# Graph-attention kernel: weight staging moved to another prologue buffer, low weight half computed inside the first step, y matmul groups kept whole and rescheduled, later lags and row order

A Trainium2 kernel in raw Bass, reviewed for correctness before it was run.

## The reference

~~~python
import numpy as np
import jax
import jax.numpy as jnp
def _softmax(x, axis=-1):
    return jax.nn.softmax(x, axis=axis)
def _gelu(x):
    return jax.nn.gelu(x, approximate=True)
def _silu(x):
    return jax.nn.silu(x)
def _sigmoid(x):
    return jax.nn.sigmoid(x)
def _layernorm(x, axis=-1, eps=1e-5):
    m = jnp.mean(x, axis=axis, keepdims=True)
    v = jnp.var(x, axis=axis, keepdims=True)
    return (x - m) / jnp.sqrt(v + eps)
def _scatter_add(tgt, idx, src, axis=0):
    return tgt.at[idx].add(src)
def _segment_sum(src, seg, n):
    return jax.ops.segment_sum(src, seg, n)
kernel_name = 'mk_adj_resnorm_d1_adj_512_c69fc3'
def setup_inputs(seed: int = 0):
    np.random.seed(seed)
    _w = jnp.asarray
    def _rec_inputs():
        import jax
        import jax.numpy as jnp
        _gk = jax.random.key(seed)
        x = -0.0002928 + 1 * jax.random.normal(jax.random.fold_in(_gk, 1), (8, 2048, 512), jnp.float32)
        _w = (1.0 + jnp.arange(2048, dtype=jnp.float32)) ** -0.5
        _w = _w / _w.mean()
        _pij = jnp.clip(0.00390625 * _w[:, None] * _w[None, :], 0.0, 1.0)
        _a = jax.random.uniform(jax.random.fold_in(_gk, 2), (8, 2048, 2048)) < _pij
        adj = _a.astype(jnp.int32)
        return x, adj
    x, adj = _rec_inputs()
    def _L0_gnn_setup():
        import jax, jax.numpy as jnp
        import numpy as np
        ALPHA = 0.2
        K_NUM = 16
        NEG_INF = -9000000000000000.0
        key = jax.random.key(seed)
        k1, k2, k3, k4 = jax.random.split(key, 4)
        B, N, F_in, F_out = (4, 2048, 512, 512)
        h = jax.random.normal(k1, (B, N, F_in), dtype=jnp.float32)
        adj = jax.random.randint(k2, (B, N, N), 0, 2, dtype=jnp.int32)
        def xavier(k, shape, gain=1.414):
            fan_in, fan_out = (shape[0], shape[1])
            bound = gain * np.sqrt(6.0 / (fan_in + fan_out))
            return jax.random.uniform(k, shape, jnp.float32, -bound, bound)
        W = xavier(k3, (F_in, F_out))
        a = xavier(k4, (2 * F_out, 1))
        return {'h': h, 'adj': adj, 'W': W, 'a': a}
    _L0_gnn_all = _L0_gnn_setup()
    _L0_gnn_in = {k: v for k, v in _L0_gnn_all.items() if k in ('W', 'a', )}
    del _L0_gnn_all
    return {
        "x": x,
        "adj": adj,
        "L0_gnn_W": _L0_gnn_in["W"],
        "L0_gnn_a": _L0_gnn_in["a"],
    }
def reference(x, adj, L0_gnn_W, L0_gnn_a):
    import jax
    import jax.numpy as jnp
    def _L0_gnn_ref(h, adj, W, a):
        import jax, jax.numpy as jnp
        import numpy as np
        ALPHA = 0.2
        K_NUM = 16
        NEG_INF = -9000000000000000.0
        F_out = W.shape[1]
        Wh = jnp.einsum('bnf,fo->bno', h, W)
        a1, a2 = (a[:F_out, 0], a[F_out:, 0])
        e_src = Wh @ a1
        e_dst = Wh @ a2
        e = e_src[:, :, None] + e_dst[:, None, :]
        e = jnp.where(e > 0, e, ALPHA * e)
        e = jnp.where(adj > 0, e, NEG_INF)
        attention = jax.nn.softmax(e, axis=2)
        topk_vals = jax.lax.top_k(attention, K_NUM)[0]
        kth = topk_vals[:, :, -1:]
        attention = jnp.where(attention < kth, 0.0, attention)
        h_prime = jnp.einsum('bij,bjo->bio', attention, Wh)
        return jax.nn.elu(h_prime)
    x = _layernorm(x + _L0_gnn_ref(x, adj, L0_gnn_W, L0_gnn_a), axis=-1)
    return x
_drawn_inputs = setup_inputs
def setup_inputs(seed=0):
    import zlib
    import numpy as np
    out = dict(_drawn_inputs(seed))
    spreads = {}
    factors = {}
    for name, (base, spread) in spreads.items():
        noise = np.random.default_rng([zlib.crc32(name.encode()), seed]).standard_normal(out[name].shape)
        drawn = base * np.exp(spread * noise) if base else spread * noise
        out[name] = jnp.asarray(drawn.astype(out[name].dtype))
    for name, factor in factors.items():
        out[name] = (out[name] * factor).astype(out[name].dtype)
    return out
~~~

## The kernel before

This version passed the check below.

Parts that the change does not touch are left out, as marked.

~~~python
import math
from contextlib import ExitStack
import concourse.bass as bass
from concourse import mybir
P = 128
FP32 = mybir.dt.float32
FP16 = mybir.dt.float16
I32 = mybir.dt.int32
ALU = mybir.AluOpType
ACT = mybir.ActivationFunctionType
AX = mybir.AxisListType
LRELU_SLOPE = 0.2
LN_EPS = 1e-5
TOP_K = 16
D_SCALE = 2.0 ** -60
NO_NEIGHBOUR = -0.25
FAR = -1.0e30
TOP_EXP = 14
E_LOG_SCALE = TOP_EXP * math.log(2.0)
Y_SCALE = 2.0 ** -25
EXP_MASK = 0x7F800000
EXP_ONE = 1 << 23
LAG_SELECT = 1
LAG_SPLIT = 2
LAG_COPY = 3
LAG_Y = 7
LAG_ELU = 12
LAG_STATS = 13
LAG_STORE = 14
def gat_kernel(nc, x, adj, w, a, out, d_scratch, wa_scratch):
    B, N, F = x.shape
    T = N // P
    CT = 4
    FT = F // P
    HT = T // 2
    NTILE = B * T
    CW = CT * P
    assert FT == CT and N % CW == 0
    x_rows = x.rearrange("b n f -> (b n) f")
    adj_rows = adj.rearrange("b i j -> (b i) j")
    out_rows = out.rearrange("b n f -> (b n) f")
    x_feat = x.rearrange("b (t p) (k f) -> b k p t f", p=P, k=FT)
    w_tiles = w.rearrange("(t p) n -> p t n", p=P)
    a_rows = a.rearrange("(k n) u -> u k n", k=2)
    ctx = ExitStack()
    with ctx:
        def sb(name, shape, dt):
            return ctx.enter_context(nc.sbuf_tensor(name, shape, dt))
        def pb(name, shape, dt):
            return ctx.enter_context(nc.psum_tensor(name, shape, dt))
        def sem(name):
            return ctx.enter_context(nc.semaphore(name))
# ... lines 53 to 133 left out
        SELECTION = 3
# ... lines 135 to 139 left out
        var_eps_ready, norm_bias_ready = sem("var_eps_ready"), sem("norm_bias_ready")
        w_hi_done = sem("w_hi_done")
        relu_ready, exp_ready, degree_ready = sem("relu_ready"), sem("exp_ready"), sem("degree_ready")
        hi_copied = sem("hi_copied")
# ... lines 144 to 155 left out
        transposed = sem("transposed")
        y_done = sem("y_done")
        h_done = sem("h_done")
        x_first = [et_hi[:, i // 2, (i % 2) * HT:(i % 2 + 1) * HT, :].rearrange("p t n -> p (t n)").bitcast(FP32)
                   .rearrange("p (t f) -> p t f", t=FT) for i in range(FT)]
        block = ctx.enter_context(nc.Block())
        def wait_apart(engine, semaphore, count):
            engine.wait_ge(semaphore, count)
            engine.nop(nofuse=True)
        SPREAD, FIRST = 3, 4
        ROW = [next(r for r in range(T) if (r * SPREAD + FIRST) % T == t) for t in range(T)]
        def rows_of(b, t):
            return bass.ds((b * T + (t - t % T) + ROW[t % T]) * P, P)
        def stored_count(g, t, lag):
            return 16 * ((g - lag - (t - lag) % 4) // 4 + 1)
        dot_tiles, at = [], 0
        for t in range(T):
            n = 0 if t >= 13 else (2 if t % 4 == 3 else 1)
            dot_tiles.append(list(range(at, at + n)))
            at += n
        assert at == T
        DOTS_DONE = 13
        X_SPLIT_AT = 4
        def walk(engine, step, drain):
            for t in range(T):
                step(0, t, lambda lag, t=t: t >= lag, True)
            with engine.Fori(1, B - 1) as b:
                for t in range(T):
                    step(b, t, lambda lag: True, True)
            for t in range(T):
                step(B - 1, t, lambda lag: True, False)
            for t in range(drain):
                step(B, t, lambda lag, t=t: t < lag, False)
        @block.sync
        def _(sp):
            def load_adj(b, t):
                sp.dma_start(adj_t[:, :], adj_rows[rows_of(b, t), :]).then_inc(adj_in, 16)
            def load_x_dot(b, t, n):
                if not isinstance(n, int) or n >= T + 2:
                    sp.wait_ge(s_dot_done, n - 1)
                    sp.wait_ge(x_abs_done, n - 1)
                sp.dma_start(x_dot[:, t % 2, :], x_rows[bass.ds((b * T + t) * P, P), :]).then_inc(x_dot_in[t % 2], 16)
            sp.dma_start(e_t[:, 0, :].rearrange("p (t n) -> p t n", t=FT), w_tiles).then_inc(w_in, 16)
            sp.dma_start(e_t[:, 1, 0:2 * F].rearrange("p (k n) -> p k n", k=2),
                         a_rows.to_broadcast([P, 2, F])).then_inc(a_in, 16)
            def load_x_first(i):
                sp.dma_start(x_first[i], x_rows[i * FT * P:(i + 1) * FT * P, :]
                             .rearrange("(t p) f -> p t f", p=P)).then_inc(x_first_in[i], 16)
            for i in range(2):
                load_x_first(i)
            sp.wait_ge(w_dot_done, 2 * FT)
            with nc.allow_non_contiguous_dma(reason="1024 words once"):
                for k in range(2):
                    sp.dma_start(wa_scratch[k, :].rearrange("(t p) -> p t", p=P),
                                 wa_col[:, k, :]).then_inc(wa_out, 16)
            sp.wait_ge(wa_out, 32)
            sp.dma_start(wa_row[:, :, :], wa_scratch.rearrange("(u k) n -> u k n", u=1)
                         .to_broadcast([P, 2, F])).then_inc(wa_in, 16)
            for i in range(2, FT):
                load_x_first(i)
            load_adj(0, 0)
            def exchange_d_out(b):
                sp.wait_ge(d_dot_done, (b + 1) * T)
                with nc.allow_non_contiguous_dma(reason="2048 words a batch"):
                    sp.dma_start(d_scratch[bass.ds(b, 1), :].rearrange("u (t p) -> p (u t)", p=P),
                                 d_next[:, :]).then_inc(d_out, 16)
            def exchange_d_in(b):
                sp.wait_ge(d_out, 16 * (b + 1))
                if not isinstance(b, int) or b:
                    sp.wait_ge(x_lo_done, b * FT * 2)
                sp.dma_start(x_stage[:, :, :, :].rearrange("p h t f -> p (h t f)"), d_scratch[bass.ds(b, 1), :].to_broadcast([P, N])).then_inc(d_row_in, 16)
            exchange_d_out(0)
            exchange_d_in(0)
            def step(b, t, has, more):
# ... lines 230 to 232 left out
                if has(0) and (more or t < T - 1):
                    sp.wait_ge(v_ready, g + 1)
                    load_adj(b, t + 1)
                if has(0):
                    if not more and t == T - 1:
                        sp.wait_ge(v_ready, g + 1)
                    sp.wait_ge(degree_ready, g + 1)
                    with nc.allow_non_contiguous_dma(reason="128 words"):
                        sp.dma_start(degree_row[:, t % 2, :],
# ... lines 242 to 249 left out
                if has(LAG_ELU - 1):
                    j = g - (LAG_ELU - 1)
                    cj = t - (LAG_ELU - 1)
                    if has(LAG_ELU + 1):
                        sp.wait_ge(res_added, j - 1)
                    sp.dma_start(res_t[:, cj % 2, :], x_rows[rows_of(b, cj), :]).then_inc(res_in[cj % 2], 16)
                if has(0):
                    k = t + 1 - X_SPLIT_AT
                    if 0 <= k < FT:
                        if k == 0:
                            sp.wait_ge(d_row_ready, b + 1)
                        for h in range(2):
                            if k or not isinstance(b, int) or b:
                                sp.wait_ge(x_lo_done, (b * FT + k) * 2 - 1 + h)
                            sp.dma_start(x_stage[:, h, :, :], x_feat[bass.ds(b, 1), k, :, h * HT:(h + 1) * HT, :]
                                         .rearrange("u p t f -> (u p) t f")).then_inc(x_stage_in[h], 16)
                if has(LAG_STORE):
                    j = g - LAG_STORE
                    slot = (t - LAG_STORE) % 4
                    sp.wait_ge(normed, j + 1)
                    sp.dma_start(out_rows[rows_of(b, t - LAG_STORE), :], ex_t[:, slot, :]).then_inc(stored[slot], 16)
            walk(sp, step, LAG_STORE)
            for slot in range(4):
                sp.wait_ge(stored[slot], 16 * (NTILE // 4))
        @block.vector
        def _(dve):
            def exponent_scale(exp_tile, max_ap, max_ready, max_count, exp_done, count, done):
                dve.wait_ge(max_ready, max_count)
                nc.vector.tensor_scalar(exp_tile[:, 0:1], max_ap.bitcast(I32), EXP_MASK, None,
                                        ALU.bitwise_and).then_inc(exp_done, 1)
                dve.wait_ge(exp_done, count + 1)
                nc.vector.tensor_scalar(exp_tile[:, 0:1], exp_tile[:, 0:1], float((TOP_EXP + 1) * EXP_ONE), None,
                                        ALU.max).then_inc(exp_done, 1)
                dve.wait_ge(exp_done, count + 2)
                nc.vector.tensor_scalar(exp_tile[:, 2:3], exp_tile[:, 0:1], float(-TOP_EXP * EXP_ONE), None,
                                        ALU.add).then_inc(exp_done, 1)
                nc.vector.tensor_scalar(exp_tile[:, 1:2], exp_tile[:, 0:1], -1.0,
                                        float((254 + TOP_EXP) * EXP_ONE), ALU.mult, ALU.add).then_inc(done, 1)
            w_f = e_t[:, 0, :].rearrange("p (t n) -> p t n", t=FT)
            a_f = e_t[:, 1, 0:2 * F].rearrange("p (k n) -> p k n", k=2)
            dve.wait_ge(w_in, 16)
            dve.wait_ge(a_in, 16)
            for k, factor in enumerate((-1.0, D_SCALE)):
                for t in range(FT):
                    if k or t:
                        dve.wait_ge(w_dot_done, k * FT + t)
                    nc.vector.scalar_tensor_tensor(out=dot_junk[:, :], in0=w_f[:, t, :], scalar=factor,
                                                   in1=a_f[:, k, :], op0=ALU.mult, op1=ALU.mult,
                                                   accum_out=wa_col[:, k, t:t + 1]).then_inc(w_dot_done, 1)
            nc.vector.tensor_reduce(w_max[:, 0:1], e_t[:, 0, :], axis=AX.X, op=ALU.max,
                                    apply_absolute_value=True).then_inc(w_max_done, 1)
            def dots(b, i):
                slot = i % 2
                dve.wait_ge(x_dot_in[slot], 16 * ((b - 1) * (T // 2) + i // 2 + 1))
                dve.wait_ge(s_dot_done, b * T + i)
                nc.vector.scalar_tensor_tensor(out=dot_junk[:, :], in0=x_dot[:, slot, :], scalar=1.0,
                                               in1=wa_row[:, 1, :], op0=ALU.mult, op1=ALU.mult,
                                               accum_out=d_next[:, i:i + 1]).then_inc(d_dot_done, 1)
                dve.wait_ge(d_dot_done, b * T + i + 1)
                nc.vector.scalar_tensor_tensor(out=dot_junk[:, :], in0=x_dot[:, slot, :], scalar=1.0,
                                               in1=wa_row[:, 0, :], op0=ALU.mult, op1=ALU.mult,
                                               accum_out=neg_s_next[:, i:i + 1]).then_inc(s_dot_done, 1)
            def reduce_x_max(b):
                dve.wait_ge(x_abs_done, (b + 1) * T)
                nc.vector.tensor_reduce(x_max[:, 0:1], xsum_next[:, :], axis=AX.X,
                                        op=ALU.max).then_inc(x_red_done, 1)
            exponent_scale(w_exp, w_max[:, 1:2], w_max_all, 1, w_exp_done, 0, w_exp_done)
            dve.wait_ge(wa_in, 16)
            for i in range(T):
                if i:
                    dve.wait_ge(d_dot_done, i)
                dve.wait_ge(x_first_in[i // FT], 16)
                nc.vector.scalar_tensor_tensor(out=dot_junk[:, :], in0=x_first[i // FT][:, i % FT, :], scalar=1.0,
                                               in1=wa_row[:, 1, :], op0=ALU.mult, op1=ALU.mult,
                                               accum_out=d_next[:, i:i + 1]).then_inc(d_dot_done, 1)
            dve.wait_ge(w_hi_done, 1)
            nc.vector.scalar_tensor_tensor(out=w_lo[:, :, :].rearrange("p t n -> p (t n)"), in0=e_t[:, 0, :],
                                           scalar=w_exp[:, 1:2].bitcast(FP32),
                                           in1=w_hi[:, :, :].rearrange("p t n -> p (t n)"),
                                           op0=ALU.mult, op1=ALU.subtract).then_inc(w_lo_done, 1)
            dve.wait_ge(d_dot_done, T)
            for i in range(T):
                if i:
                    dve.wait_ge(s_dot_done, i)
                nc.vector.scalar_tensor_tensor(out=dot_junk[:, :], in0=x_first[i // FT][:, i % FT, :], scalar=1.0,
                                               in1=wa_row[:, 0, :], op0=ALU.mult, op1=ALU.mult,
                                               accum_out=neg_s_next[:, i:i + 1]).then_inc(s_dot_done, 1)
            reduce_x_max(0)
            def step(b, t, has, more):
                g = b * T + t
                slot = t % 2
                last = (t - 1) % 2
                if has(0):
                    if t == 0:
# ... lines 344 to 346 left out
                        nc.vector.tensor_copy(neg_s[:, :], neg_s_next[:, :])
                        nc.vector.tensor_scalar(s_relu[:, :], neg_s_next[:, :], -4.0 * D_SCALE, None, ALU.mult)
                        nc.vector.tensor_scalar(s_off[:, :], neg_s_next[:, :], -LRELU_SLOPE, E_LOG_SCALE,
                                                ALU.mult, ALU.add).then_inc(s_ready, 1)
                    if t == 0:
                        dve.wait_ge(d_row_ready, b + 1)
# ... lines 353 to 355 left out
                    nc.vector.scalar_tensor_tensor(out=v_t[:, slot, :], in0=adj_t[:, :], scalar=0.5,
                                                   in1=d_row[:, :], op0=ALU.subtract,
                                                   op1=ALU.min).then_inc(v_ready, 1)
                    wait_apart(dve, v_ready, g + 1)
                    nc.vector.max(top[:, slot, 0:8], v_t[:, slot, :]).then_inc(top8_ready, 1)
                    dve.wait_ge(top8_ready, g + 1)
                    nc.vector.tensor_scalar(row_scale[:, slot, 0:1], top[:, slot, 0:1], NO_NEIGHBOUR, -1.0 / D_SCALE,
                                            ALU.is_ge, ALU.mult)
                    nc.vector.tensor_scalar(row_scale[:, slot, 1:2], top[:, slot, 0:1], NO_NEIGHBOUR,
                                            LRELU_SLOPE / D_SCALE, ALU.is_ge,
                                            ALU.mult).then_inc(row_scale_ready, 1)
                if has(0):
                    dve.wait_ge(row_scale_ready, g + 1)
                    if t == 0:
                        dve.wait_ge(s_ready, b + 1)
                    nc.vector.scalar_tensor_tensor(out=neg_z[:, slot:slot + 1], in0=top[:, slot, 0:1],
                                                   scalar=row_scale[:, slot, 0:1], in1=neg_s[:, ROW[t]:ROW[t] + 1],
                                                   op0=ALU.mult, op1=ALU.add).then_inc(neg_z_ready, 1)
                if has(LAG_STORE):
                    i = g - LAG_STORE
                    ni = t - LAG_STORE
                    dve.wait_ge(rstd_ready, i + 1)
                    if has(LAG_STORE + 2):
                        dve.wait_ge(normed, i - 1)
                    nc.vector.scalar_tensor_tensor(out=norm_bias[:, ni % 2:ni % 2 + 1],
                                                   in0=mean_var[:, ni % 2, 0:1], scalar=-1.0,
                                                   in1=rstd[:, ni % 2:ni % 2 + 1], op0=ALU.mult,
                                                   op1=ALU.mult).then_inc(norm_bias_ready, 1)
                if has(LAG_STATS):
                    j = g - LAG_STATS
# ... lines 386 to 390 left out
                if has(0):
                    dve.wait_ge(neg_z_ready, g + 1)
                    nc.vector.scalar_tensor_tensor(out=neg_m[:, slot:slot + 1], in0=neg_z[:, slot:slot + 1],
                                                   scalar=LRELU_SLOPE, in1=neg_z[:, slot:slot + 1],
                                                   op0=ALU.mult, op1=ALU.min).then_inc(neg_m_ready, 1)
                if has(LAG_STATS):
                    dve.wait_ge(u_ready, j + 1)
# ... lines 398 to 401 left out
                if has(0):
                    dve.wait_ge(neg_m_ready, g + 1)
                    nc.vector.tensor_tensor(exp_bias[:, slot:slot + 1], s_off[:, ROW[t]:ROW[t] + 1],
                                            neg_m[:, slot:slot + 1], ALU.add).then_inc(bias_ready, 1)
                if has(0) and t == 1:
                    exponent_scale(x_exp, x_max[:, 1:2], x_max_all, b + 1, x_exp_done, 3 * b, x_scale_ready)
                if has(LAG_STATS):
# ... lines 409 to 411 left out
                if has(LAG_COPY):
# ... lines 413 to 415 left out
                    dve.wait_ge(transposed, 2 * c + 2)
                    if has(LAG_COPY + 2 * CT) and tc % CT == 0:
                        dve.wait_ge(y_done, c - CT)
                    nc.vector.tensor_copy(et_lo[:, chunk, :, col:col + P],
                                          tr_ps[1][:, :, :]).then_inc(lo_copied, 1)
                if has(LAG_SELECT):
                    dve.wait_ge(degree_row_in[last], 16 * ((g - 1 - last) // 2 + 1))
                    nc.vector.tensor_reduce(degree_max[:, 0:1], degree_row[:, last, :], axis=AX.X,
                                            op=ALU.max).then_inc(degree_max_ready, 1)
                    dve.wait_ge(degree_max_ready, g)
                    nc.vector.tensor_scalar(crowded[:, 0:1], degree_max[:, 0:1], TOP_K + 0.5,
                                            None, ALU.is_gt).then_inc(crowded_ready, 1)
                    dve.wait_ge(exp_ready, g)
                    nc.vector.reciprocal(z_inv[:, last:last + 1], z_sum[:, last:last + 1]).then_inc(z_inv_ready, 1)
                    wait_apart(dve, crowded_ready, g)
                    with dve.If(dve.value_load(crowded[0:1, 0:1], min_val=0, max_val=1)):
                        rest = rest_t[:, :]
                        nc.vector.match_replace(out=rest, in_to_replace=top[:, last, 0:8],
                                                in_values=v_t[:, last, :], imm_value=FAR)
                        nc.vector.tensor_scalar(thr_base[:, 0:1], top[:, last, 0:1], NO_NEIGHBOUR, FAR,
                                                ALU.is_lt, ALU.mult).then_inc(selection, 1)
                        wait_apart(dve, selection, SELECTION * (g - 1) + 1)
                        nc.vector.max(top[:, last, 8:16], rest).then_inc(selection, 1)
                        dve.wait_ge(selection, SELECTION * (g - 1) + 2)
                        nc.vector.scalar_tensor_tensor(out=thr[:, 0:1], in0=top[:, last, 15:16],
                                                       scalar=NO_NEIGHBOUR, in1=thr_base[:, 0:1],
                                                       op0=ALU.max, op1=ALU.add).then_inc(selection, 1)
                        dve.wait_ge(selection, SELECTION * g)
                        nc.vector.scalar_tensor_tensor(out=e_t[:, last, :], in0=v_t[:, last, :],
                                                       scalar=thr[:, 0:1], in1=e_t[:, last, :],
                                                       op0=ALU.is_ge, op1=ALU.mult)
                    with dve.Else():
                        dve.sem_inc(selection, SELECTION)
                if has(0) and t == 1:
                    dve.wait_ge(x_exp_done, 3 * b + 3)
                    nc.vector.tensor_scalar(unscale[:, :], x_exp[:, 2:3].bitcast(FP32),
                                            w_exp[:, 2:3].bitcast(FP32), 1.0 / Y_SCALE,
                                            ALU.mult, ALU.mult).then_inc(unscale_ready, 1)
                    dve.wait_ge(unscale_ready, b + 1)
                if has(LAG_SELECT):
                    dve.wait_ge(z_inv_ready, g)
                    nc.vector.tensor_scalar(h_scale[:, (t - 1) % T:(t - 1) % T + 1], z_inv[:, last:last + 1],
                                            unscale[:, 0:1], None, ALU.mult).then_inc(h_scale_ready, 1)
                if has(0) and more:
                    for i in dot_tiles[t]:
                        dots(b + 1, i)
                if has(0) and more and t == DOTS_DONE:
                    reduce_x_max(b + 1)
                if has(0) and 0 <= t - X_SPLIT_AT < FT:
                    k = t - X_SPLIT_AT
                    for h in range(2):
                        dve.wait_ge(x_hi_done, (b * FT + k) * 2 + h + 1)
                        nc.vector.scalar_tensor_tensor(out=x_lo[:, h * HT:(h + 1) * HT, k * P:(k + 1) * P],
                                                       in0=x_stage[:, h, :, :], scalar=x_exp[:, 1:2].bitcast(FP32),
                                                       in1=x_hi[:, h * HT:(h + 1) * HT, k * P:(k + 1) * P],
                                                       op0=ALU.mult, op1=ALU.subtract).then_inc(x_lo_done, 1)
            walk(dve, step, LAG_STORE)
        @block.scalar
        def _(act):
            act.wait_ge(w_in, 16)
            act.wait_ge(w_exp_done, 4)
            nc.scalar.activation(w_hi[:, :, :].rearrange("p t n -> p (t n)"), e_t[:, 0, :], ACT.Copy,
                                 scale=w_exp[:, 1:2].bitcast(FP32)).then_inc(w_hi_done, 1)
            def take_degrees(b, t):
                slot = t % 2
                act.wait_ge(adj_in, 16 * (b * T + t + 1))
                if t >= 2 or not isinstance(b, int) or b:
                    act.wait_ge(degree_row_in[slot], 16 * (b * (T // 2) + t // 2))
                nc.scalar.activation(adj_t[:, :], adj_t[:, :], ACT.Relu,
                                     accum_out=degree[:, slot:slot + 1]).then_inc(degree_ready, 1)
            def abs_sums(n, i, x_tile, x_in, count):
                act.wait_ge(x_in, count)
                if not isinstance(n, int) or n:
                    act.wait_ge(x_abs_done, n)
                nc.scalar.activation(abs_junk[:, :], x_tile, ACT.Abs,
                                     accum_out=xsum_next[:, i:i + 1]).then_inc(x_abs_done, 1)
            def copy_d_row(b):
                act.wait_ge(d_row_in, 16 * (b + 1))
                nc.scalar.activation(d_row[:, :], x_stage[:, :, :, :].rearrange("p h t f -> p (h t f)"),
                                     ACT.Copy).then_inc(d_row_ready, 1)
            for i in range(T):
                abs_sums(i, i, x_first[i // FT][:, i % FT, :], x_first_in[i // FT], 16)
            take_degrees(0, 0)
            copy_d_row(0)
            def step(b, t, has, more):
                g = b * T + t
                slot = t % 2
                if has(LAG_SPLIT):
                    f = g - LAG_SPLIT
                    act.wait_ge(h_scale_ready, f + 1)
                    if has(LAG_SPLIT + 1):
                        act.wait_ge(transposed, 2 * f - 1)
                        act.wait_ge(e_lo_done, f)
                    nc.scalar.activation(e_hi[:, :], e_t[:, slot, :], ACT.Copy).then_inc(e_hi_done, 1)
                if has(LAG_COPY):
                    c = g - LAG_COPY
# ... lines 512 to 514 left out
                    if has(LAG_COPY + 2 * CT) and tc % CT == 0:
                        act.wait_ge(y_done, c - CT)
                    nc.scalar.activation(et_hi[:, chunk, :, col:col + P], tr_ps[0][:, :, :],
                                         ACT.Copy).then_inc(hi_copied, 1)
                if has(LAG_Y):
                    q = g - LAG_Y
                    tq = t - LAG_Y
                    act.wait_ge(y_done, q + 1)
                    if has(LAG_Y + 2):
                        act.wait_ge(y_lo_done, q - 1)
                    nc.scalar.activation(y_f[:, tq % 2, :], y_ps[tq % 2][:, :], ACT.Copy, scale=Y_SCALE)
                    if has(LAG_Y + 2 * CT) and tq % CT == 0:
                        act.wait_ge(h_done, q - CT)
                    nc.scalar.activation(y_hi[:, (tq // CT) % 2, tq % CT, :], y_ps[tq % 2][:, :], ACT.Copy,
                                         scale=Y_SCALE).then_inc(y_copied, 1)
                if has(1):
                    act.wait_ge(bias_ready, g)
                    act.wait_ge(l_ready, g)
                    nc.scalar.activation(e_t[:, 1 - slot, :], e_t[:, 1 - slot, :], ACT.Exp,
                                         bias=exp_bias[:, 1 - slot:2 - slot], scale=row_scale[:, 1 - slot, 1:2],
                                         accum_out=z_sum[:, 1 - slot:2 - slot]).then_inc(exp_ready, 1)
                if has(0):
                    act.wait_ge(v_ready, g + 1)
                    if t == 0:
                        act.wait_ge(s_ready, b + 1)
                    if has(2):
                        act.wait_ge(e_lo_done, g - 1)
                    else:
                        act.wait_ge(w_lo_done, 1)
                    nc.scalar.activation(e_t[:, slot, :], v_t[:, slot, :], ACT.Relu,
                                         bias=s_relu[:, ROW[t]:ROW[t] + 1], scale=4.0).then_inc(relu_ready, 1)
                if has(0) and more and t == T - 1:
                    copy_d_row(b + 1)
                if has(LAG_ELU):
                    j = g - LAG_ELU
                    tj = t - LAG_ELU
                    act.wait_ge(h_done, j + 1)
                    act.wait_ge(h_scale_ready, j + 1)
# ... lines 553 to 560 left out
                if has(LAG_STORE):
# ... lines 562 to 564 left out
                    nc.scalar.activation(ex_t[:, ni, :], ex_t[:, ni, :], ACT.Identity, bias=norm_bias[:, ni % 2:ni % 2 + 1],
                                         scale=rstd[:, ni % 2:ni % 2 + 1]).then_inc(normed, 1)
                if has(0) and (more or t < T - 1):
                    take_degrees(b, t + 1)
                if has(0) and more:
                    for i in dot_tiles[t]:
                        abs_sums((b + 1) * T + i, i, x_dot[:, i % 2, :], x_dot_in[i % 2],
                                 16 * (b * (T // 2) + i // 2 + 1))
                if has(0) and X_SPLIT_AT <= t < X_SPLIT_AT + FT:
# ... lines 574 to 576 left out
                    if has(T):
                        act.wait_ge(y_done, (b - 1) * T + T - CT + k + 1)
                    for h in range(2):
                        act.wait_ge(x_stage_in[h], 16 * (b * FT + k + 1))
                        nc.scalar.activation(x_hi[:, h * HT:(h + 1) * HT, k * P:(k + 1) * P], x_stage[:, h, :, :],
                                             ACT.Copy, scale=x_exp[:, 1:2].bitcast(FP32)).then_inc(x_hi_done, 1)
            walk(act, step, LAG_STORE)
        @block.gpsimd
        def _(pool):
# ... lines 586 to 600 left out
            def step(b, t, has, more):
                g = b * T + t
                if has(LAG_SPLIT):
# ... lines 604 to 607 left out
                    nc.gpsimd.tensor_tensor(e_lo[:, :], e_t[:, t % 2, :], e_hi[:, :],
                                            ALU.subtract).then_inc(e_lo_done, 1)
                if has(LAG_Y):
                    q = g - LAG_Y
                    tq = t - LAG_Y
                    pool.wait_ge(y_copied, q + 1)
                    nc.gpsimd.tensor_tensor(y_lo[:, (tq // CT) % 2, tq % CT, :], y_f[:, tq % 2, :],
                                            y_hi[:, (tq // CT) % 2, tq % CT, :], ALU.subtract).then_inc(y_lo_done, 1)
                if has(0):
                    pool.wait_ge(relu_ready, g + 1)
                    nc.gpsimd.tensor_tensor(e_t[:, t % 2, :], v_t[:, t % 2, :], e_t[:, t % 2, :], ALU.add).then_inc(l_ready, 1)
                if has(LAG_ELU):
                    i = g - LAG_ELU
# ... lines 621 to 625 left out
                if has(LAG_STATS):
# ... lines 627 to 631 left out
                    nc.gpsimd.tensor_tensor(rstd[:, tj % 2:tj % 2 + 1], mean_var[:, tj % 2, 1:2],
                                            minus_half[:, :], ALU.pow).then_inc(rstd_ready, 1)
                if has(0) and more and t == DOTS_DONE + 1:
                    all_max(b + 1)
            walk(pool, step, LAG_STATS)
        @block.tensor
        def _(pe):
            def transpose_tile(f, first):
                for h, (part, ready, copied) in enumerate(((e_hi, e_hi_done, hi_copied), (e_lo, e_lo_done, lo_copied))):
                    pe.wait_ge(ready, f + 1)
                    if not first:
                        pe.wait_ge(copied, f)
                    for c in range(T):
                        last = nc.tensor.transpose(tr_ps[h][:, c, :], part[:, c * P:(c + 1) * P], ident[:, :])
                    last.then_inc(transposed, 1)
            def y_part(q, tq, b, first_two, first_half):
                k, chunk = tq % CT, (tq // CT) % 2
                if k == 0 and first_half:
                    pe.wait_ge(hi_copied, q + CT)
                    pe.wait_ge(lo_copied, q + CT)
                pe.wait_ge(x_lo_done, 2 * (b * FT + k + 1))
                if not first_two and first_half:
                    pe.wait_ge(y_copied, q - 1)
                for c in range(HT) if first_half else range(HT, T):
                    xh, xl = x_hi[:, c, k * P:(k + 1) * P], x_lo[:, c, k * P:(k + 1) * P]
                    eh, el = et_hi[:, chunk, c, :], et_lo[:, chunk, c, :]
                    acc = y_ps[tq % 2][:, :]
                    nc.tensor.matmul(acc, xh, eh, start=(c == 0), stop=False)
                    nc.tensor.matmul(acc, xh, el, start=False, stop=False)
                    last = nc.tensor.matmul(acc, xl, eh, start=False, stop=(c == T - 1))
                if not first_half:
                    last.then_inc(y_done, 1)
            def h_tile(j, tj, first_two):
                k, chunk = tj % CT, (tj // CT) % 2
                if k == 0:
                    pe.wait_ge(y_lo_done, j + CT)
                if not first_two:
                    pe.wait_ge(elu_parts_ready, j - 1)
                for c in range(FT):
                    yh, yl = y_hi[:, chunk, c, k * P:(k + 1) * P], y_lo[:, chunk, c, k * P:(k + 1) * P]
                    acc = h_ps[tj % 2][:, :]
                    nc.tensor.matmul(acc, yh, w_hi[:, c, :], start=(c == 0), stop=False)
                    nc.tensor.matmul(acc, yh, w_lo[:, c, :], start=False, stop=False)
                    last = nc.tensor.matmul(acc, yl, w_hi[:, c, :], start=False, stop=(c == FT - 1))
                last.then_inc(h_done, 1)
            pe.wait_ge(ident_ready, 1)
            pe.wait_ge(w_lo_done, 1)
            for f in range(CT):
                transpose_tile(f, f == 0)
            U = 2 * CT
            def eight(u, lo=0, hi=0):
                for t in range(U):
                    g = u * U + t
                    y_part(g, t, g // T, bool(lo) and t < 2, True)
                    if not (hi and t >= U - CT):
                        transpose_tile(g + CT, False)
                    y_part(g, t, g // T, bool(lo) and t < 2, False)
                    if not (lo and t < CT):
                        h_tile(g - CT, t - CT, bool(lo) and t - CT < 2)
            eight(0, lo=1)
            with pe.Fori(1, NTILE // U - 1) as u:
                eight(u)
            eight(NTILE // U - 1, hi=1)
            for t in range(CT):
                h_tile(NTILE - CT + t, U - CT + t, False)
def kernel(**inputs):
    import numpy as np
    import concourse.bacc as bacc
    from concourse.bass_utils import run_bass_kernel_spmd
    nc = bacc.Bacc("TRN2", target_bir_lowering=False, num_devices=1, dynamic_dma_scratch_size=128)
    arrays, args = {}, []
    for name in ("x", "adj", "L0_gnn_W", "L0_gnn_a"):
        arr = np.ascontiguousarray(inputs[name])
        arrays[f"in_{name}"] = arr
        args.append(nc.dram_tensor(f"in_{name}", arr.shape, mybir.dt.from_np(arr.dtype), kind="ExternalInput").ap())
    B, N, F = inputs["x"].shape
    args.append(nc.dram_tensor("out_0", (B, N, F), FP32, kind="ExternalOutput").ap())
    args.append(nc.dram_tensor("d_scratch", (B, N), FP32, kind="Internal").ap())
    args.append(nc.dram_tensor("wa_scratch", (2, F), FP32, kind="Internal").ap())
# ... lines 711 to 714 left out
~~~

## The change

The change shortens the serial start of the kernel. W is staged in `rest_t` instead of `e_t` slot 0, so the first relu no longer waits for `w_lo`, and `w_lo` is computed during step 0 because only the h matmuls need it. On TensorE each y group now runs as one uninterrupted accumulation placed after the next tile's transpose, except the very first group. `LAG_Y`, `X_SPLIT_AT` and `FIRST` each move by one, so evacuation, x splitting and crowded row tiles match the later y groups.

~~~diff
--- before.py
+++ after.py
@@ -22,9 +22,9 @@
 EXP_ONE = 1 << 23
 LAG_SELECT = 1
 LAG_SPLIT = 2
 LAG_COPY = 3
-LAG_Y = 7
+LAG_Y = 8
 LAG_ELU = 12
 LAG_STATS = 13
 LAG_STORE = 14
 def gat_kernel(nc, x, adj, w, a, out, d_scratch, wa_scratch):
@@ -161,9 +161,9 @@
         block = ctx.enter_context(nc.Block())
         def wait_apart(engine, semaphore, count):
             engine.wait_ge(semaphore, count)
             engine.nop(nofuse=True)
-        SPREAD, FIRST = 3, 4
+        SPREAD, FIRST = 3, 5
         ROW = [next(r for r in range(T) if (r * SPREAD + FIRST) % T == t) for t in range(T)]
         def rows_of(b, t):
             return bass.ds((b * T + (t - t % T) + ROW[t % T]) * P, P)
         def stored_count(g, t, lag):
@@ -174,9 +174,9 @@
             dot_tiles.append(list(range(at, at + n)))
             at += n
         assert at == T
         DOTS_DONE = 13
-        X_SPLIT_AT = 4
+        X_SPLIT_AT = 5
         def walk(engine, step, drain):
             for t in range(T):
                 step(0, t, lambda lag, t=t: t >= lag, True)
             with engine.Fori(1, B - 1) as b:
@@ -194,9 +194,9 @@
                 if not isinstance(n, int) or n >= T + 2:
                     sp.wait_ge(s_dot_done, n - 1)
                     sp.wait_ge(x_abs_done, n - 1)
                 sp.dma_start(x_dot[:, t % 2, :], x_rows[bass.ds((b * T + t) * P, P), :]).then_inc(x_dot_in[t % 2], 16)
-            sp.dma_start(e_t[:, 0, :].rearrange("p (t n) -> p t n", t=FT), w_tiles).then_inc(w_in, 16)
+            sp.dma_start(rest_t[:, :].rearrange("p (t n) -> p t n", t=FT), w_tiles).then_inc(w_in, 16)
             sp.dma_start(e_t[:, 1, 0:2 * F].rearrange("p (k n) -> p k n", k=2),
                          a_rows.to_broadcast([P, 2, F])).then_inc(a_in, 16)
             def load_x_first(i):
                 sp.dma_start(x_first[i], x_rows[i * FT * P:(i + 1) * FT * P, :]
@@ -284,9 +284,9 @@
                 nc.vector.tensor_scalar(exp_tile[:, 2:3], exp_tile[:, 0:1], float(-TOP_EXP * EXP_ONE), None,
                                         ALU.add).then_inc(exp_done, 1)
                 nc.vector.tensor_scalar(exp_tile[:, 1:2], exp_tile[:, 0:1], -1.0,
                                         float((254 + TOP_EXP) * EXP_ONE), ALU.mult, ALU.add).then_inc(done, 1)
-            w_f = e_t[:, 0, :].rearrange("p (t n) -> p t n", t=FT)
+            w_f = rest_t[:, :].rearrange("p (t n) -> p t n", t=FT)
             a_f = e_t[:, 1, 0:2 * F].rearrange("p (k n) -> p k n", k=2)
             dve.wait_ge(w_in, 16)
             dve.wait_ge(a_in, 16)
             for k, factor in enumerate((-1.0, D_SCALE)):
@@ -295,9 +295,9 @@
                         dve.wait_ge(w_dot_done, k * FT + t)
                     nc.vector.scalar_tensor_tensor(out=dot_junk[:, :], in0=w_f[:, t, :], scalar=factor,
                                                    in1=a_f[:, k, :], op0=ALU.mult, op1=ALU.mult,
                                                    accum_out=wa_col[:, k, t:t + 1]).then_inc(w_dot_done, 1)
-            nc.vector.tensor_reduce(w_max[:, 0:1], e_t[:, 0, :], axis=AX.X, op=ALU.max,
+            nc.vector.tensor_reduce(w_max[:, 0:1], rest_t[:, :], axis=AX.X, op=ALU.max,
                                     apply_absolute_value=True).then_inc(w_max_done, 1)
             def dots(b, i):
                 slot = i % 2
                 dve.wait_ge(x_dot_in[slot], 16 * ((b - 1) * (T // 2) + i // 2 + 1))
@@ -321,13 +321,8 @@
                 dve.wait_ge(x_first_in[i // FT], 16)
                 nc.vector.scalar_tensor_tensor(out=dot_junk[:, :], in0=x_first[i // FT][:, i % FT, :], scalar=1.0,
                                                in1=wa_row[:, 1, :], op0=ALU.mult, op1=ALU.mult,
                                                accum_out=d_next[:, i:i + 1]).then_inc(d_dot_done, 1)
-            dve.wait_ge(w_hi_done, 1)
-            nc.vector.scalar_tensor_tensor(out=w_lo[:, :, :].rearrange("p t n -> p (t n)"), in0=e_t[:, 0, :],
-                                           scalar=w_exp[:, 1:2].bitcast(FP32),
-                                           in1=w_hi[:, :, :].rearrange("p t n -> p (t n)"),
-                                           op0=ALU.mult, op1=ALU.subtract).then_inc(w_lo_done, 1)
             dve.wait_ge(d_dot_done, T)
             for i in range(T):
                 if i:
                     dve.wait_ge(s_dot_done, i)
@@ -370,8 +365,14 @@
                         dve.wait_ge(s_ready, b + 1)
                     nc.vector.scalar_tensor_tensor(out=neg_z[:, slot:slot + 1], in0=top[:, slot, 0:1],
                                                    scalar=row_scale[:, slot, 0:1], in1=neg_s[:, ROW[t]:ROW[t] + 1],
                                                    op0=ALU.mult, op1=ALU.add).then_inc(neg_z_ready, 1)
+                if t == 0 and not has(1):
+                    dve.wait_ge(w_hi_done, 1)
+                    nc.vector.scalar_tensor_tensor(out=w_lo[:, :, :].rearrange("p t n -> p (t n)"), in0=rest_t[:, :],
+                                                   scalar=w_exp[:, 1:2].bitcast(FP32),
+                                                   in1=w_hi[:, :, :].rearrange("p t n -> p (t n)"),
+                                                   op0=ALU.mult, op1=ALU.subtract).then_inc(w_lo_done, 1)
                 if has(LAG_STORE):
                     i = g - LAG_STORE
                     ni = t - LAG_STORE
                     dve.wait_ge(rstd_ready, i + 1)
@@ -426,8 +427,10 @@
                     nc.vector.tensor_scalar(crowded[:, 0:1], degree_max[:, 0:1], TOP_K + 0.5,
                                             None, ALU.is_gt).then_inc(crowded_ready, 1)
                     dve.wait_ge(exp_ready, g)
                     nc.vector.reciprocal(z_inv[:, last:last + 1], z_sum[:, last:last + 1]).then_inc(z_inv_ready, 1)
+                    if not has(2):
+                        dve.wait_ge(w_lo_done, 1)
                     wait_apart(dve, crowded_ready, g)
                     with dve.If(dve.value_load(crowded[0:1, 0:1], min_val=0, max_val=1)):
                         rest = rest_t[:, :]
                         nc.vector.match_replace(out=rest, in_to_replace=top[:, last, 0:8],
@@ -473,9 +476,9 @@
         @block.scalar
         def _(act):
             act.wait_ge(w_in, 16)
             act.wait_ge(w_exp_done, 4)
-            nc.scalar.activation(w_hi[:, :, :].rearrange("p t n -> p (t n)"), e_t[:, 0, :], ACT.Copy,
+            nc.scalar.activation(w_hi[:, :, :].rearrange("p t n -> p (t n)"), rest_t[:, :], ACT.Copy,
                                  scale=w_exp[:, 1:2].bitcast(FP32)).then_inc(w_hi_done, 1)
             def take_degrees(b, t):
                 slot = t % 2
                 act.wait_ge(adj_in, 16 * (b * T + t + 1))
@@ -539,9 +542,9 @@
                         act.wait_ge(s_ready, b + 1)
                     if has(2):
                         act.wait_ge(e_lo_done, g - 1)
                     else:
-                        act.wait_ge(w_lo_done, 1)
+                        act.wait_ge(w_dot_done, 2 * FT)
                     nc.scalar.activation(e_t[:, slot, :], v_t[:, slot, :], ACT.Relu,
                                          bias=s_relu[:, ROW[t]:ROW[t] + 1], scale=4.0).then_inc(relu_ready, 1)
                 if has(0) and more and t == T - 1:
                     copy_d_row(b + 1)
@@ -643,27 +646,28 @@
                         pe.wait_ge(copied, f)
                     for c in range(T):
                         last = nc.tensor.transpose(tr_ps[h][:, c, :], part[:, c * P:(c + 1) * P], ident[:, :])
                     last.then_inc(transposed, 1)
-            def y_part(q, tq, b, first_two, first_half):
+            def y_group(q, tq, b, first_two):
                 k, chunk = tq % CT, (tq // CT) % 2
-                if k == 0 and first_half:
+                if k == 0:
                     pe.wait_ge(hi_copied, q + CT)
                     pe.wait_ge(lo_copied, q + CT)
                 pe.wait_ge(x_lo_done, 2 * (b * FT + k + 1))
-                if not first_two and first_half:
+                if not first_two:
                     pe.wait_ge(y_copied, q - 1)
-                for c in range(HT) if first_half else range(HT, T):
+                for c in range(T):
                     xh, xl = x_hi[:, c, k * P:(k + 1) * P], x_lo[:, c, k * P:(k + 1) * P]
                     eh, el = et_hi[:, chunk, c, :], et_lo[:, chunk, c, :]
                     acc = y_ps[tq % 2][:, :]
                     nc.tensor.matmul(acc, xh, eh, start=(c == 0), stop=False)
                     nc.tensor.matmul(acc, xh, el, start=False, stop=False)
                     last = nc.tensor.matmul(acc, xl, eh, start=False, stop=(c == T - 1))
-                if not first_half:
-                    last.then_inc(y_done, 1)
+                last.then_inc(y_done, 1)
             def h_tile(j, tj, first_two):
                 k, chunk = tj % CT, (tj // CT) % 2
+                if first_two:
+                    pe.wait_ge(w_lo_done, 1)
                 if k == 0:
                     pe.wait_ge(y_lo_done, j + CT)
                 if not first_two:
                     pe.wait_ge(elu_parts_ready, j - 1)
@@ -674,19 +678,20 @@
                     nc.tensor.matmul(acc, yh, w_lo[:, c, :], start=False, stop=False)
                     last = nc.tensor.matmul(acc, yl, w_hi[:, c, :], start=False, stop=(c == FT - 1))
                 last.then_inc(h_done, 1)
             pe.wait_ge(ident_ready, 1)
-            pe.wait_ge(w_lo_done, 1)
             for f in range(CT):
                 transpose_tile(f, f == 0)
             U = 2 * CT
             def eight(u, lo=0, hi=0):
                 for t in range(U):
                     g = u * U + t
-                    y_part(g, t, g // T, bool(lo) and t < 2, True)
+                    if lo and t == 0:
+                        y_group(g, t, 0, True)
                     if not (hi and t >= U - CT):
                         transpose_tile(g + CT, False)
-                    y_part(g, t, g // T, bool(lo) and t < 2, False)
+                    if not (lo and t == 0):
+                        y_group(g, t, g // T, bool(lo) and t < 2)
                     if not (lo and t < CT):
                         h_tile(g - CT, t - CT, bool(lo) and t - CT < 2)
             eight(0, lo=1)
             with pe.Fori(1, NTILE // U - 1) as u:
~~~

## The check

The check is the build for the chip, then a run in the instruction-level simulator with its race detector on. The run must end, and the outputs must be finite and agree with the reference within bounds. The ways it can end:

A. it passes
B. a data race: two accesses to the same memory (SBUF, PSUM or DRAM) that nothing orders, a PSUM bank conflict among them
C. a semaphore race: a wait that different increments can meet, or an increment or clear that is not ordered with a wait and can change what the wait sees
D. deadlock or hang: instructions wait on each other for ever, whether the build finds the cycle, the simulator stops, or the run times out
E. NaN or inf turns up in an output or on the way
F. wrong values: finite, but they differ from the reference by more than the check allows
G. a read of memory that was never written or still holds another tile's data, or an access out of bounds
H. the build refuses the kernel: no space, an operand or instruction that the hardware rules do not allow, or a check of the builder such as low-precision accumulation
I. the chip stops the program with an error

## The review, before the run

**`rest_t` as W's home.** The w DMA writes it (`w_in`). The readers are the w dots, the w max, ACT's `w_hi` and DVE's `w_lo`. The first later writer is `match_replace`, at g=1 at the earliest.
- `if not has(2): dve.wait_ge(w_lo_done, 1)` fires exactly there: in the first pass at t=1, `has(2)` is false; in the loop, the last pass and the drain it is true.
- ACT's read is ordered by `dve.wait_ge(w_hi_done, 1)`. The max is ordered through `w_max_all`, and the dots through `wa_in`.
- `rest_t` is declared in omitted lines. It must be fp32 [128, 2048]. `match_replace` over `v_t[:, last, :]` implies the width, and keys scaled by 2^-60 imply fp32. If `dot_junk` were a view of it, W would be destroyed. Nothing shown suggests that, but it is the least visible point.

**`w_lo` placement.** `if t == 0 and not has(1)` is true only in `step(0, 0)`. In the drain `0 < 1` makes `has(1)` true, so the count reaches 1 once. PE waits in `h_tile` when `first_two`, at t=4 and 5 of `eight(0, lo=1)`, before any use of `w_hi` or `w_lo`. `w_lo_done` implies `w_hi_done`.

**`e_t`.** Slot 0 has no prologue user now. Slot 1 holds `a`, read by eight dots. ACT's wait `w_dot_done, 2 * FT` is 8, and the dots increment it 2×4 times. `x_first` lies in `et_hi`; its DVE reads still precede ACT's copies through `s_ready`.

**PE order against ACT, with numbers.** Iteration g is now transpose(g+4), y(g), h(g-4).
- transpose(g+4) needs the split of step g+6 and the copy of tile g+3, also step g+6.
- y(g) needs `y_copied >= g-1`, so y(g-2), which ACT copies at step g+6. For k=0 it also needs tile g+3 copied.
- ACT step g+8 first splits tile g+6, waiting for the high transpose of g+5. That follows y(g) and h(g-4).
- h(g-4) needs `y_lo_done >= g`, from step g+7, and elu parts of h(g-6), from step g+6. There is no cycle.
- In the prologue, y(0) needs copies 0..3 (step 6) and x_lo k=0 (step 5). transpose(4) is first demanded at ACT step 7, so this closes.
- ELU at step j+12 needs y(j+3) from step j+11, one step of slack.

**Chunk reuse.** Copy c at a chunk start waits `y_done >= c - CT`. For c=8 that is 4, so y(0..3) have left chunk 0. y(3) precedes transpose(8) on PE. The y_hi reuse guard `LAG_Y + 2 * CT` is now 16; q=8 falls on b=1, t=0, where `has` is true and it waits for h_done 4. Parities hold because shifting by 8 preserves `tq % 2` and `(tq // CT) % 2`.

**x split.** At step bT+5+k ACT overwrites x_hi block k after y_done bT-3+k, meaning y(bT-4+k). It has already evacuated y(bT-3+k) in that step. PE uses the new block at y(bT+k), demanded at step bT+k+8.
SP's load of k at t=4+k waits for x_lo k-1 from DVE step t, the old relation. Step 7 now combines this wait with two dot tiles. The omitted x_dot loads stand before the x_stage load, and even tile 9 needs only tile 7's dots, so SP does not block itself. `exchange_d_in` needs the split finished, now step 8, well before the dots end at 12.

**Row order.** 3 is coprime to 16, so `ROW` stays a permutation. The shown adjacency, residual, store and bias accesses all use it.

**PSUM and numerics.** `start=(c == 0)` and `stop=(c == T - 1)` now sit in one loop. The Trainium skill's PSUM page says a first matmul clears written bits for its bank and quadrants; no other group opens in the same y bank meanwhile. The arithmetic is the same.

**Drain.** ACT drains 14 steps and Pool 13; y needs 8.

The least trusted place is the hidden declaration of `rest_t`, then the SP waits at t=5..7.

A 0.86, B 0.04, C 0.01, D 0.03, E 0.01, F 0.02, G 0.01, H 0.02, I 0.00

Forecast: A

## The result

The version passed the check.

## Which parts matter

Each of these was run through the same check:

- the change without its part at lines 178 to 288 (from `X_SPLIT_AT = 4`) of the kernel before: read memory that it had not written, or went out of bounds ("RuntimeError: Attempt to read data for sbuf tensor rest_t (id: 9) accessed memory that's uninitialized")
- the change without its part at lines 299 to 374 (from `nc.vector.tensor_reduce(w_max[:, 0:1], e_t[:, 0, :], axis=AX.X, op=ALU`) of the kernel before: read memory that it had not written, or went out of bounds ("RuntimeError: Attempt to read data for sbuf tensor e_t (id: 8) accessed memory that's uninitialized")

## Why

**W's new home.** W now has one writer, `sp.dma_start(rest_t[:, :]...)` with `w_in`, and four kinds of reader: the dots through `w_f`, the `w_max` reduce, ACT's `w_hi` and DVE's `w_lo`. All of them had to move together. The two runs with a part left out decide this point.

- Without the part at lines 178 to 288, W and `w_f` stay in `e_t` slot 0 while the later readers use `rest_t`. The check stopped on an uninitialised read of `rest_t`. The message names no instruction; in code order the reduce is first, since `w_hi` waits for `w_exp_done` 4.
- Without the part at lines 299 to 374, the reduce reads `e_t[:, 0, :]`, which nothing has filled by then. The check stopped on `e_t`.

**Reuse of `rest_t`.** The next writer shown is `match_replace`, first possible at g=1. `if not has(2): dve.wait_ge(w_lo_done, 1)` runs there, because in the first pass `has(2)` is false at t=1. In the drain only t=0 has `LAG_SELECT`, and `has(2)` is true. ACT's read of W is covered as well, since `w_lo` waits for `w_hi_done`.

**`w_lo` once, before its users.** `t == 0 and not has(1)` holds only in `step(0, 0)`; in the drain `0 < 1` makes `has(1)` true. PE waits for `w_lo_done` in `h_tile` when `first_two`, which is t=4 and t=5 of `eight(0, lo=1)`, before any matmul on `w_hi` or `w_lo`. It replaces the early PE wait and orders those reads directly. The waits shown also order them indirectly: DVE waits for `w_lo_done` at g=1, before it gives the `x_lo_done` counts that PE's y groups wait for.

**`e_t` slot 1.** It holds `a` until the eight dots finish. `act.wait_ge(w_dot_done, 2 * FT)` asks for 8, and the loop gives 2×4.

**PE order.** From g=1 on, iteration g is transpose(g+4), y(g), h(g-4), with h starting at g=4 and the transposes ending at the last tile; at g=0, y(0) comes before transpose(4).
- transpose(g+4) needs the split and the previous copies of step g+6.
- y(g) needs `y_copied` g-1, whose last tile ACT evacuates at step g+6.
- h(g-4) needs at most `y_lo_done` g, given at Pool step g+7.
- ACT step g+8 then asks for y(g) and for the high transpose of tile g+5. Each of these needs comes from an earlier step, so no cycle closes among them.
- With `LAG_Y = 10`, h(j) at a chunk start would need `y_lo` of tile j+3 from Pool step j+13. ELU of tile j at step j+12 already waits for `h_done`, so that count closes a cycle (not run).

**x blocks.** `X_SPLIT_AT` and `LAG_Y` moved by one together. At step bT+5+k ACT has already evacuated y(bT-3+k), so the wait for y(bT-4+k) is met before `x_hi` block k is overwritten.

**Reuse of `y_hi`.** `LAG_Y + 2 * CT` is 16. The first reuse, q=8, falls at g=16, where `has` is true and the wait asks for four h tiles.

**Row order.** 3 and 16 share no factor, so `ROW` is still a permutation.

**Not settled.** Both runs stop over the staging buffer, so neither tests `LAG_Y`, the PE order, `FIRST` or, on its own, `X_SPLIT_AT`. The guard before `match_replace` may not have been put to the test either. At g=1 the finished tile is `ROW[0]` = 9, whose rows expect about 5 neighbours against a limit of 16, so the branch was very likely not taken there. That is an estimate, not run.

## On a chip

The Trainium skill's PSUM page says that two engines in one bank and quadrant at once make the run end with an error status, and the new PE order changes which writes overlap ACT and DVE reads. The waits shown order each buffer, but the bank layout is in lines left out, so the pass rests on the race detector here. Nothing shown measures whether the new schedule is faster.

## The review in hindsight

The forecast of A was right. The deciding step was listing W's readers and then finding the first later writer, with the note that `if not has(2): dve.wait_ge(w_lo_done, 1)` "fires exactly there". The two runs with a part left out confirm that the reader list is one place where this change could break. The PE order was closed by counting steps rather than by trusting the new lag.

One reason given is narrower than it needs to be: "Parities hold because shifting by 8 preserves `tq % 2`". ACT and Pool index with `tq` itself, so the slots agree with PE for any lag, since T is a multiple of 8. The conclusion stands. The review also did not note that the guarded `match_replace` depends on the data and may never run at g=1.

## What to carry to other kernels

When a staged operand moves to another buffer, list every reader across all engines and move them together. Here leaving either group behind gave an uninitialised read, once in the new buffer and once in the old one. Then find the first later writer of the new buffer and check that its waits cover every reader; if that writer sits under a data-dependent branch, a pass may not have exercised it. When lags move, recount each wait as "needed at step X, given at step Y".
